# A change to a kernel

A Trainium2 kernel in Tile. Each change is traced through the code before it is run; then its result is given, and at the end why.

## The inputs

From the reference program:

~~~python
kernel_name = 'mk_hybrid_d1_jaxref_r4_ed8cb4'
~~~

The reference program's inputs, by name, type and shape:

~~~text
L0_attn_a_u: float32 [2, 2048, 256]
L0_attn_a_W_in: float32 [1288, 256]
L0_attn_a_conv_w: float32 [768, 4]
L0_attn_a_conv_b: float32 [768]
L0_attn_a_dt_bias: float32 [8]
L0_attn_a_A_log: float32 [8]
L0_attn_a_D: float32 [8]
L0_attn_a_norm_w: float32 [512]
L0_attn_a_W_out: float32 [256, 512]
L0_attn_b_w_qkv: float32 [3072, 256]
L0_attn_b_w_out: float32 [256, 1024]
L0_attn_b_ln_w: float32 [256]
L0_attn_b_ln_b: float32 [256]
L0_ffn_Wr: float32 [8, 256]
L0_ffn_br: float32 [8]
L0_ffn_Wl1: float32 [8, 256, 1024]
L0_ffn_bl1: float32 [8, 1024]
L0_ffn_Wl2: float32 [8, 512, 256]
L0_ffn_bl2: float32 [8, 256]
L0_ffn_biases_N: float32 [8]
~~~

## The kernel

This version passes the check below. Parts that the changes do not touch are left out, as marked.

~~~python
from contextlib import ExitStack
import concourse.bass as bass
import concourse.tile as tile
from concourse import mybir
from concourse.masks import make_identity
from concourse._compat import with_exitstack
F32 = mybir.dt.float32
AF = mybir.ActivationFunctionType
ALU = mybir.AluOpType
AX = mybir.AxisListType
P = 128
DM = 256
KD = DM // P
NB, L = 2, 2048
GT = 4
TG = GT * P
NS = L // TG
EPS = 1e-5
DI = 512
NH, HD = 8, 64
# ... lines 21 to 26 left out
NE, FH = 8, 512
NHT = FH // P
NT = NB * L
TT = 2 * P
NTT = 2 * NT // TT + NE - 1
I32 = mybir.dt.int32
# ... lines 33 to 57 left out
):
    nc = tc.nc
    const = ctx.enter_context(tc.tile_pool(name="const", bufs=1))
    xpool = ctx.enter_context(tc.tile_pool(name="x", bufs=1))
    rt1 = ctx.enter_context(tc.tile_pool(name="rt1", bufs=1))
    rt2 = ctx.enter_context(tc.tile_pool(name="rt2", bufs=2))
    lnp = ctx.enter_context(tc.tile_pool(name="ln", bufs=2))
    ps = ctx.enter_context(tc.tile_pool(name="ps", bufs=2, space=bass.MemoryType.PSUM))
    def bank(tag, name):
        return ps.tile([P, 512], F32, tag=tag, name=name)
    order = [(b, s) for s in range(NS) for b in range(NB)]
    xg = {}
    def flat(ap):
        return ap.rearrange("b l d -> (b l) d")
    def x_rows(ap, b, s):
        r = b * L + s * TG
        return ap[r : r + TG, :].rearrange("(t p) d -> p t d", p=P)
    def load_x(ap, b, s):
        xg[b, s] = xpool.tile([P, GT, DM], F32, tag=f"x{b}{s}", name=f"x{b}{s}")
        nc.sync.dma_start(xg[b, s], x_rows(ap, b, s))
    ident = const.tile([P, P], F32, name="ident")
    make_identity(nc, ident)
    ones = const.tile([P, P], F32, name="ones")
    nc.gpsimd.memset(ones, 1.0)
    tri = const.tile([P, P], F32, name="tri")
    nc.gpsimd.affine_select(
        out=tri, in_=ones, pattern=[[1, P]], compare_op=ALU.is_ge, fill=0.0, base=0, channel_multiplier=-1
    )
    low = const.tile([P, P], F32, name="low")
    nc.gpsimd.affine_select(
        out=low, in_=ones, pattern=[[-1, P]], compare_op=ALU.is_gt, fill=0.0, base=0, channel_multiplier=1
    )
    pair = const.tile([P, P], F32, name="pair")
# ... lines 91 to 93 left out
    before = const.tile([P, NE, NE], F32, name="before")
    nc.gpsimd.affine_select(
        out=before,
        in_=ones[:, : NE * NE].rearrange("p (n m) -> p n m", n=NE),
        pattern=[[1, NE], [-1, NE]],
        compare_op=ALU.is_gt,
# ... lines 100 to 103 left out
    mhalf = const.tile([P, GT], F32, name="mhalf")
    nc.gpsimd.memset(mhalf, -0.5)
    load_x(flat(u), *order[0])
    ssm_w = tc.tile_pool(name="ssm_w", bufs=1)
    ssm_wp = ssm_w.__enter__()
    w_in_sb = ssm_wp.tile([P, KD, w_in.shape[1]], F32, name="w_in_sb")
    nc.sync.dma_start(w_in_sb, w_in.rearrange("(k p) e -> p k e", p=P))
    def load_const(name, shape, src):
        t = const.tile(shape, F32, name=name)
# ... lines 113 to 119 left out
    norm_sb = load_const("norm_sb", [P, DI // P], norm_w)
    for g in order[1:]:
        load_x(flat(u), *g)
    w_out_sb = ssm_wp.tile([P, DI // P, DM], F32, name="w_out_sb")
    nc.sync.dma_start(w_out_sb, w_out.rearrange("(k p) d -> p k d", p=P))
    lnw_sb = load_const("lnw_sb", [P, KD], ln_w)
    lnb_sb = load_const("lnb_sb", [P, KD], ln_b)
    wr_sb = load_const("wr_sb", [P, KD, NE], w_r.rearrange("(k p) n -> p k n", p=P))
    br_sb = load_const("br_sb", [P, NE], b_r.partition_broadcast(P))
    bias_sb = load_const("bias_sb", [P, NE], biases.partition_broadcast(P))
    def count(name, shape, pattern, base=0, mult=0):
        t = const.tile(shape, F32, name=name)
        nc.gpsimd.iota(t, pattern, base=base, channel_multiplier=mult, allow_small_or_imprecise_dtypes=True)
        return t
    region = count("region", [P, NE], [[NT, NE]], base=-1)
    token = count("token", [P, NT // P], [[P, NT // P]], mult=1)
    nth = count("nth", [P, NTT], [[1, NTT]])
    steps = count("steps", [P, NT // TT], [[TT, NT // TT]])
    nr = (NE * NT + TT) // P
    lane = const.tile([P, nr], I32, name="lane")
    nc.gpsimd.iota(lane, [[1, nr]], base=0, channel_multiplier=nr)
    nc.vector.tensor_scalar(lane, lane, P - 1, None, ALU.bitwise_and)
    empty = const.tile([P, nr, 2], F32, name="empty")
    nc.gpsimd.memset(empty, 0.0)
    nc.vector.tensor_scalar(empty[:, :, 0], lane, float(NT), None, ALU.add)
    zero = const.tile([P, DM], F32, name="zero")
    nc.gpsimd.memset(zero, 0.0)
    def layernorm(x, name):
        st = lnp.tile([P, GT, 6], F32, tag="st", name=f"st_{name}")
        mv = lnp.tile([P, GT, 2], F32, tag="mv", name=f"mv_{name}")
        for t in range(GT):
            nc.vector.bn_stats(st[:, t, :], x[:, t, :])
            nc.vector.bn_aggr(mv[:, t, :], st[:, t, :])
        rs = lnp.tile([P, GT], F32, tag="rs", name=f"rs_{name}")
        nc.vector.tensor_scalar(rs, mv[:, :, 1], EPS, None, ALU.add)
        nc.gpsimd.tensor_tensor(rs, rs, mhalf, ALU.pow)
        xn = lnp.tile([P, GT, DM], F32, tag="xn", name=f"xn_{name}")
        for t in range(GT):
            nc.vector.tensor_scalar(
                xn[:, t, :], x[:, t, :], mv[:, t, 0:1], rs[:, t : t + 1], ALU.subtract, ALU.mult
            )
        return xn
    def transpose_group(dst, xn, name, scale=None, bias=None):
        for k in range(KD):
            pt = bank("T", f"pt_{name}_{k}")
            for t in range(GT):
                nc.tensor.transpose(pt[:, t * P : (t + 1) * P], xn[:, t, k * P : (k + 1) * P], ident)
            if scale is None:
                nc.scalar.copy(dst[:, k, :], pt)
            else:
# ... lines 170 to 176 stand in the diff
        nc.vector.tensor_scalar(aneg, aneg, -1.0, None, ALU.mult)
        for k in range(DI // P):
            nc.vector.tensor_scalar(
                w_out_sb[:, k, :], w_out_sb[:, k, :], norm_sb[:, k : k + 1], None, ALU.mult
            )
        tails, state = {}, {}
        for b in range(NB):
            tails[b] = s1.tile([P, NC, KC - 1], F32, tag=f"tail{b}", name=f"tail{b}")
            nc.gpsimd.memset(tails[b], 0.0)
            state[b] = s1.tile([P, DI], F32, tag=f"h{b}", name=f"h{b}")
            nc.gpsimd.memset(state[b], 0.0)
        ZX = DI + NC * P
        def project(b, s):
            nm = f"{b}{s}"
            xn = layernorm(xg[b, s], f"a{nm}")
            xT = s2.tile([P, KD, TG], F32, tag="xT", name=f"xT_{nm}")
            transpose_group(xT, xn, f"a{nm}")
            pd = bank("T", f"pd_{nm}")
            for t in range(GT):
                for k in range(KD):
                    nc.tensor.matmul(
                        pd[:, t * NH : (t + 1) * NH],
                        xT[:, k, t * P : (t + 1) * P],
                        w_in_sb[:, k, ZX : ZX + NH],
                        start=(k == 0),
                        stop=(k == KD - 1),
                    )
            v = s2.tile([P, GT, NH], F32, tag="v", name=f"v_{nm}")
            nc.vector.tensor_tensor(
                v,
                pd[:, : GT * NH].rearrange("p (t h) -> p t h", t=GT),
                dtb.unsqueeze(1).to_broadcast([P, GT, NH]),
                ALU.add,
            )
            sz = s2.tile([P, GT, DI], F32, tag="sz", name=f"sz_{nm}")
            for t in range(GT):
                pz = bank("A", f"pz_{nm}_{t}")
                for k in range(KD):
                    nc.tensor.matmul(
                        pz,
                        xT[:, k, t * P : (t + 1) * P],
                        w_in_sb[:, k, 0:DI],
                        start=(k == 0),
                        stop=(k == KD - 1),
                    )
                nc.scalar.activation(sz[:, t, :], pz, AF.Silu)
            pre = s1.tile([P, NC, KC - 1 + TG], F32, tag="pre", name=f"pre_{nm}")
            xc = s2.tile([P, NC, TG], F32, tag="xc", name=f"xc_{nm}")
            nc.gpsimd.tensor_copy(pre[:, :, 0 : KC - 1], tails[b])
            for c in range(NC):
                pc = bank("A", f"pc_{nm}_{c}")
                for k in range(KD):
# ... lines 229 to 277 left out
            nc.tensor.matmul(pe[:, 0:n], tri, daf, start=True, stop=True)
            nc.tensor.matmul(pe[:, n : 2 * n], ones, daf, start=True, stop=True)
            dec = s2.tile([P, 2, GT, NH], F32, tag="dec", name=f"dec_{nm}")
            nc.scalar.activation(dec.rearrange("p j t h -> p (j t h)"), pe[:, 0 : 2 * n], AF.Exp)
            return dict(sz=sz, xc=xc, dt=dt, da=da, dec=dec)
        def chunk_front(b, s, t, g):
            nm = f"{b}{s}{t}"
            xc, ts = g["xc"], slice(t * P, (t + 1) * P)
            per_head = [P, NH, HD]
            at = s2.tile([P, NH, P], F32, tag="at", name=f"at_{nm}")
            nc.gpsimd.tensor_tensor(
                at,
                tri.unsqueeze(1).to_broadcast([P, NH, P]),
                g["da"][:, t, :].unsqueeze(2).to_broadcast([P, NH, P]),
                ALU.mult,
            )
            atf = at.rearrange("p h i -> p (h i)")
            lt = s2.tile([P, NH, P], F32, tag="lt", name=f"lt_{nm}")
            ltf = lt.rearrange("p h i -> p (h i)")
            for j in range(2):
                pq = bank("B", f"pq_{nm}_{j}")
                nc.tensor.matmul(pq, low, atf[:, j * 512 : (j + 1) * 512], start=True, stop=True)
                nc.scalar.activation(ltf[:, j * 512 : (j + 1) * 512], pq, AF.Exp)
            px = bank("T", f"px_{nm}")
            for c in range(DI // P):
                nc.tensor.transpose(px[:, c * P : (c + 1) * P], xc[:, c, ts], ident)
            pxh = px.rearrange("p (h d) -> p h d", h=NH)
            dtx = s2.tile([P, DI], F32, tag="dtx", name=f"dtx_{nm}")
            dtxh = dtx.rearrange("p (h d) -> p h d", h=NH)
            nc.vector.tensor_tensor(dtxh, pxh, g["dt"][:, t, :].unsqueeze(2).to_broadcast(per_head), ALU.mult)
            xd = s2.tile([P, DI], F32, tag="xd", name=f"xd_{nm}")
            nc.vector.tensor_tensor(
                xd.rearrange("p (h d) -> p h d", h=NH), pxh, dsk.unsqueeze(2).to_broadcast(per_head), ALU.mult
            )
            pb = bank("T", f"pb_{nm}")
            nc.tensor.transpose(pb[:, 0:P], xc[:, 4, ts], ident)
            nc.tensor.matmul(pb[:, P : 2 * P], xc[:, 4, ts], xc[:, 5, ts], start=True, stop=True)
            bt = s2.tile([P, P], F32, tag="bt", name=f"bt_{nm}")
            nc.scalar.copy(bt, pb[:, 0:P])
            gm = s2.tile([P, P], F32, tag="gm", name=f"gm_{nm}")
            nc.vector.tensor_tensor(gm, pb[:, P : 2 * P], tri, ALU.mult)
            wx = s2.tile([P, DI], F32, tag="wx", name=f"wx_{nm}")
            nc.gpsimd.tensor_tensor(
                wx.rearrange("p (h d) -> p h d", h=NH), dtxh, lt[:, :, P - 1 : P].to_broadcast(per_head), ALU.mult
            )
            nc.vector.tensor_tensor(lt, lt, gm.unsqueeze(1).to_broadcast([P, NH, P]), ALU.mult)
            return dict(lt=lt, dtx=dtx, xd=xd, bt=bt, wx=wx)
        def chunk_back(b, s, t, g, f):
            nm = f"{b}{s}{t}"
            ts = slice(t * P, (t + 1) * P)
            per_head = [P, NH, HD]
# ... lines 329 to 335 stand in the diff
                g["dec"][:, 0, t, :].unsqueeze(2).to_broadcast(per_head),
                ALU.mult,
            )
            ph = bank("C", f"ph_{nm}")
            nc.tensor.matmul(ph, f["bt"], f["wx"], start=True, stop=True)
            hh = h.rearrange("p (h d) -> p h d", h=NH)
            nc.gpsimd.tensor_tensor(hh, hh, g["dec"][:, 1, t, :].unsqueeze(2).to_broadcast(per_head), ALU.mult)
            nc.vector.tensor_tensor(h, h, ph, ALU.add)
            pi = bank("C", f"pi_{nm}")
            for i in range(NH):
                nc.tensor.matmul(
                    pi[:, i * HD : (i + 1) * HD],
                    f["lt"][:, i, :],
# ... lines 349 to 352 left out
            nc.gpsimd.tensor_tensor(y, y, f["xd"], ALU.add)
            nc.vector.tensor_tensor(y, y, pi, ALU.add)
            nc.gpsimd.tensor_tensor(y, y, g["sz"][:, t, :], ALU.mult)
            sq = s1.tile([P, DI], F32, tag="sq", name=f"sq_{nm}")
            ss = s2.tile([P, 1], F32, tag="ss", name=f"ss_{nm}")
            nc.scalar.activation(sq, y, AF.Square, accum_out=ss)
            nc.vector.tensor_scalar(ss, ss, 1.0 / DI, EPS, ALU.mult, ALU.add)
            nc.gpsimd.tensor_tensor(ss, ss, mhalf[:, 0:1], ALU.pow)
            pt = bank("T", f"pty_{nm}")
            for c in range(DI // P):
                nc.tensor.transpose(pt[:, c * P : (c + 1) * P], y[:, c * P : (c + 1) * P], ident)
            yt = s2.tile([P, DI], F32, tag="yt", name=f"yt_{nm}")
            nc.scalar.copy(yt, pt)
            po = bank("C", f"po_{nm}")
            for c in range(DI // P):
                nc.tensor.matmul(
                    po[:, 0:DM],
# ... lines 370 to 372 left out
                    stop=(c == DI // P - 1),
                )
            x = xg[b, s][:, t, :]
            nc.vector.scalar_tensor_tensor(x, po[:, 0:DM], ss, x, ALU.mult, ALU.add)
        chunks = [(b, s, t) for b, s in order for t in range(GT)]
        groups = {order[0]: project(*order[0])}
        front = chunk_front(*chunks[0], groups[order[0]])
        for i, (b, s, t) in enumerate(chunks):
            if t == 1:
                j = order.index((b, s)) + 1
                if j < len(order):
                    groups[order[j]] = project(*order[j])
            this = front
            if i + 1 < len(chunks):
# ... lines 387 to 637 stand in the diff
        SCALE = DM ** -0.5
        def attend(s):
            for i in range(2):
                load_x(ffn.acc, i, s)
            xT = []
            for i in range(2):
                x = xg[i, s]
                xl = layernorm(x, f"l{i}{s}")
                nc.gpsimd.tensor_tensor(x, x, xl, ALU.add)
                xn = layernorm(xl, f"m{i}{s}")
                t = a2.tile([P, KD, TG], F32, tag=f"xT{i}", name=f"axT_{i}{s}")
                transpose_group(t, xn, f"m{i}{s}", lnw_sb, lnb_sb)
                xT.append(t)
            xd = a2.tile([P, KD, TG], F32, tag="xdT", name=f"axd_{s}")
            nc.gpsimd.tensor_tensor(xd, xT[0], xT[1], ALU.subtract)
            oT = [a1.tile([P, NA, TG], F32, tag=f"oT{i}", name=f"oT_{i}{s}") for i in range(2)]
            def proj(tag, j, c, src, nm):
                p = bank(tag, nm)
                for k in range(KD):
                    nc.tensor.matmul(
# ... lines 658 to 661 left out
                        stop=(k == KD - 1),
                    )
                return p
            def scores(c):
                nm = f"{s}{c}"
                pk = proj("A", 1, c, xd, f"pk_{nm}")
                kd = a2.tile([P, TG], F32, tag="kd", name=f"kd_{nm}")
                nc.scalar.mul(kd, pk, SCALE)
                qk = []
                for i in range(2):
                    pq = proj("A", 0, c, xT[i], f"pq_{nm}{i}")
                    t = a2.tile([P, TG], F32, tag=f"qk{i}", name=f"qk{i}_{nm}")
                    nc.vector.tensor_tensor(t, pq, kd, ALU.mult)
                    qk.append(t)
                return qk
            def mix(c, qk):
                nm = f"{s}{c}"
                pvd = proj("B", 2, c, xd, f"pvd_{nm}")
                pv1 = proj("B", 2, c, xT[1], f"pv1_{nm}")
                pr = []
                for i in range(2):
                    psc = bank("C", f"psc_{nm}{i}")
                    nc.tensor.matmul(psc, pair, qk[i], start=True, stop=True)
                    t = a2.tile([P, TG], F32, tag=f"pr{i}", name=f"pr{i}_{nm}")
                    nc.scalar.activation(t, psc, AF.Sigmoid)
                    pr.append(t)
                for i in range(2):
                    o = oT[i][:, c, :]
                    nc.vector.tensor_tensor(o, pvd, pr[i], ALU.mult)
                    nc.vector.tensor_tensor(o, pv1, o, ALU.add)
            waiting = None
            for c in range(NA):
                qk = scores(c)
                if waiting is not None:
# ... lines 696 to 698 left out
            for i in range(2):
                for t in range(0, GT, 2):
                    po = bank("T", f"pao_{s}{i}{t}")
                    for j in range(2):
                        for c in range(NA):
                            nc.tensor.matmul(
                                po[:, j * DM : (j + 1) * DM],
                                oT[i][:, c, (t + j) * P : (t + j + 1) * P],
                                w_o_sb[:, c, :],
                                start=(c == 0),
                                stop=(c == NA - 1),
                            )
                    x = xg[i, s][:, t : t + 2, :]
# ... lines 712 to 720 stand in the diff
        for h in range(2):
            r = b * L + h * (L // 2)
            q = nc.sync if h else nc.scalar
            q.dma_start(
                out[b, h * (L // 2) : (h + 1) * (L // 2), :].rearrange("(p r) d -> p (r d)", p=P),
                last.acc[r : r + L // 2, :].rearrange("(p r) d -> p (r d)", p=P),
            )
_OUT = ((NB, L, DM), "float32")
def _laid_out(i):
    import numpy as np
    def a(x):
        return np.ascontiguousarray(np.asarray(x))
    def g(name):
        return np.asarray(i[name])
    def columns(v):
        return a(v.reshape(-1, P).T)
    m, b, f = "L0_attn_a_", "L0_attn_b_", "L0_ffn_"
    return {
        "u": a(g(m + "u")),
        "w_in": a(g(m + "W_in").T),
# ... lines 741 to 746 left out
        "w_out": a(g(m + "W_out").T),
        "w_qkv": a(g(b + "w_qkv").reshape(AH, 3, AD, DM).transpose(3, 1, 0, 2).reshape(DM, 3 * AW)),
        "w_o": a(g(b + "w_out").T),
        "ln_w": columns(g(b + "ln_w")),
        "ln_b": columns(g(b + "ln_b")),
        "w_r": a(g(f + "Wr").T),
        "b_r": a(g(f + "br")),
        "wl1": a(g(f + "Wl1")),
        "bl1": a(g(f + "bl1").reshape(NE, 2 * NHT, P).transpose(2, 0, 1)),
        "wl2": a(g(f + "Wl2")),
        "bl2": a(g(f + "bl2")),
# ... lines 758 to 776 left out
~~~

## The check

Each version is built for the chip and then run in the instruction-level simulator with its race detector on. The run must end, and the outputs must be finite and agree with the reference within bounds. A version can fail by a data race, a semaphore race, a deadlock, NaN or inf, wrong values, a read of memory that it has not written, or a refusal by the build. The simulator fills memory that was never written with NaN and refuses most reads of bytes that still belong to an earlier tile. Tile gives a tile its slot at its first write; tiles of one tag take their slots in the order in which the code first writes them, while other ready work may be reordered; a deadlock over slots is found when the kernel is built.

## Change 1, to the kernel above

~~~diff
--- before.py
+++ after.py
@@ -170,7 +170,264 @@
                 nc.scalar.activation(
                     dst[:, k, :], pt, AF.Identity, bias=bias[:, k : k + 1], scale=scale[:, k : k + 1]
                 )
-    resid = tc.dram_tile([NT + P, DM], F32, name="resid")
+    def apart(i, group, reason):
+        tc.declare_no_dep(i.ins, group=group, reason=reason)
+        tc.add_to_no_dep_group(group, i.ins)
+    class Experts:
+        def __init__(self, name, acc):
+            self.name, self.acc = name, acc
+            self.table = tc.dram_tile([(NE * NT + TT), 2], F32, name=f"table_{name}")
+            self.xnd = tc.dram_tile([NT + P, DM], F32, name=f"xnd_{name}")
+            nc.sync.dma_start(self.table.rearrange("(p r) c -> p r c", p=P), empty)
+            for to in (self.xnd, acc):
+                nc.sync.dma_start(to[NT:, :], zero)
+            self.off = rt2.tile([P, NE], F32, tag=f"off{name}", name=f"off0_{name}")
+            nc.gpsimd.tensor_copy(self.off, region)
+        def prepare(self, b, s):
+            name = self.name
+            nm = f"{name}{b}{s}"
+            x = xg[b, s]
+            nc.sync.dma_start(x_rows(self.acc, b, s), x)
+            xn = layernorm(x, nm)
+            nc.sync.dma_start(x_rows(self.xnd, b, s), xn)
+            xT = rt2.tile([P, KD, TG], F32, tag="rxT", name=f"rxT_{nm}")
+            transpose_group(xT, xn, nm)
+            pr = bank("T", f"pr_{nm}")
+            for t in range(GT):
+                for k in range(KD):
+                    nc.tensor.matmul(
+                        pr[:, t * NE : (t + 1) * NE],
+                        xT[:, k, t * P : (t + 1) * P],
+                        wr_sb[:, k, :],
+                        start=(k == 0),
+                        stop=(k == KD - 1),
+                    )
+            gn, gnn = [P, GT, NE], [P, GT, NE, NE]
+            sc = rt2.tile(gn, F32, tag="sc", name=f"sc_{nm}")
+            nc.vector.tensor_tensor(
+                sc,
+                pr[:, : GT * NE].rearrange("p (t n) -> p t n", t=GT),
+                br_sb.unsqueeze(1).to_broadcast(gn),
+                ALU.add,
+            )
+            se = rt2.tile(gn, F32, tag="se", name=f"se_{nm}")
+            nc.vector.tensor_tensor(se, sc, bias_sb.unsqueeze(1).to_broadcast(gn), ALU.add)
+            gt = rt2.tile(gnn, F32, tag="gt", name=f"gt_{nm}")
+            eq = rt2.tile(gnn, F32, tag="eq", name=f"eq_{nm}")
+            mine = se.unsqueeze(3).to_broadcast(gnn)
+            other = se.unsqueeze(2).to_broadcast(gnn)
+            nc.vector.tensor_tensor(gt, other, mine, ALU.is_gt)
+            nc.vector.tensor_tensor(eq, other, mine, ALU.is_equal)
+            nc.vector.tensor_tensor(eq, eq, before.unsqueeze(1).to_broadcast(gnn), ALU.mult)
+            nc.vector.tensor_tensor(gt, gt, eq, ALU.add)
+            sel = rt2.tile(gn, F32, tag="sel", name=f"sel_{nm}")
+            nc.vector.tensor_reduce(sel, gt, AX.X, ALU.add)
+            nc.vector.tensor_scalar(sel, sel, 1.5, None, ALU.is_lt)
+            pk = bank("T", f"pk_{nm}")
+            n = GT * NE
+            self_ = sel.rearrange("p t n -> p (t n)")
+            nc.tensor.matmul(pk[:, 0:n], tri, self_, start=True, stop=True)
+            nc.tensor.matmul(pk[:, n : 2 * n], ones, self_, start=True, stop=True)
+            offs = rt2.tile(gn, F32, tag="offs", name=f"offs_{nm}")
+            nc.vector.tensor_copy(offs[:, 0, :], self.off)
+            for t in range(GT):
+                if t + 1 < GT:
+                    to = offs[:, t + 1, :]
+                else:
+                    self.off = to = rt2.tile([P, NE], F32, tag=f"off{name}", name=f"off_{nm}")
+                nc.vector.tensor_tensor(to, offs[:, t, :], pk[:, n + t * NE : n + (t + 1) * NE], ALU.add)
+            slot = rt2.tile(gn, F32, tag="slot", name=f"slot_{nm}")
+            nc.vector.tensor_tensor(slot, offs, pk[:, 0:n].rearrange("p (t n) -> p t n", t=GT), ALU.add)
+            nc.vector.tensor_tensor(slot, slot, sel, ALU.mult)
+            hi = rt2.tile([P, GT], F32, tag="hi", name=f"hi_{nm}")
+            lo = rt2.tile([P, GT], F32, tag="lo", name=f"lo_{nm}")
+            nc.vector.tensor_reduce(hi, slot, AX.X, ALU.max)
+            nc.vector.tensor_reduce(lo, slot, AX.X, ALU.add)
+            at = rt2.tile([P, GT, 2], I32, tag="at", name=f"at_{nm}")
+            nc.vector.tensor_tensor(at[:, :, 0], lo, hi, ALU.subtract)
+            nc.vector.tensor_copy(at[:, :, 1], hi)
+            mx = rt2.tile([P, GT], F32, tag="mx", name=f"mx_{nm}")
+            nc.vector.tensor_reduce(mx, sc, AX.X, ALU.max)
+            nc.vector.tensor_tensor(sc, sc, mx.unsqueeze(2).to_broadcast(gn), ALU.subtract)
+            nc.scalar.activation(sc, sc, AF.Exp)
+            w = rt2.tile(gn, F32, tag="w", name=f"w_{nm}")
+            nc.vector.tensor_tensor(w, sel, sc, ALU.mult)
+            nc.vector.tensor_reduce(mx, w, AX.X, ALU.add)
+            nc.vector.reciprocal(mx, mx)
+            nc.vector.tensor_tensor(w, w, mx.unsqueeze(2).to_broadcast(gn), ALU.mult)
+            g0 = (b * NS + s) * GT
+            pay = rt2.tile([P, GT, 2, 2], F32, tag="pay", name=f"pay_{nm}")
+            ids = token[:, g0 : g0 + GT]
+            nc.vector.tensor_copy(pay[:, :, :, 0], ids.unsqueeze(2).to_broadcast([P, GT, 2]))
+            nc.vector.tensor_tensor(slot, slot, hi.unsqueeze(2).to_broadcast(gn), ALU.is_equal)
+            nc.vector.tensor_tensor(slot, slot, w, ALU.mult)
+            nc.vector.tensor_reduce(pay[:, :, 1, 1], slot, AX.X, ALU.add)
+            nc.vector.tensor_tensor(w, w, slot, ALU.subtract)
+            nc.vector.tensor_reduce(pay[:, :, 0, 1], w, AX.X, ALU.add)
+            for t in range(GT):
+                for c in range(2):
+                    i = nc.gpsimd.indirect_dma_start(
+                        out=self.table,
+                        out_offset=bass.IndirectOffsetOnAxis(ap=at[:, t, c : c + 1], axis=0),
+                        in_=pay[:, t, c, :],
+                        in_offset=None,
+                    )
+                    apart(i, f"table_{name}", "slots differ")
+        def plan(self):
+            name = self.name
+            cnt = rt1.tile([P, NE], F32, tag="cnt", name=f"cnt_{name}")
+            nc.vector.tensor_tensor(cnt, self.off, region, ALU.subtract)
+            nk = NT // TT
+            over = rt1.tile([P, NE, nk], F32, tag="over", name=f"over_{name}")
+            nc.vector.tensor_tensor(
+                over,
+                cnt.unsqueeze(2).to_broadcast([P, NE, nk]),
+                steps.unsqueeze(1).to_broadcast([P, NE, nk]),
+                ALU.is_gt,
+            )
+            tiles = rt1.tile([P, NE], F32, tag="tiles", name=f"tiles_{name}")
+            nc.vector.tensor_reduce(tiles, over, AX.X, ALU.add)
+            cum = rt1.tile([P, NE], F32, tag="cum", name=f"cum_{name}")
+            cm = rt1.tile([P, NE, NE], F32, tag="cm", name=f"cm_{name}")
+            nc.vector.tensor_tensor(cm, before, tiles.unsqueeze(1).to_broadcast([P, NE, NE]), ALU.mult)
+            nc.vector.tensor_reduce(cum, cm, AX.X, ALU.add)
+            nc.vector.tensor_tensor(cum, cum, tiles, ALU.add)
+            tn = [P, NTT, NE]
+            past = rt1.tile(tn, F32, tag="past", name=f"past_{name}")
+            nc.vector.tensor_tensor(
+                past, nth.unsqueeze(2).to_broadcast(tn), cum.unsqueeze(1).to_broadcast(tn), ALU.is_ge
+            )
+            e = rt1.tile([P, NTT], F32, tag="e", name=f"e_{name}")
+            nc.vector.tensor_reduce(e, past, AX.X, ALU.add)
+            nc.vector.tensor_tensor(past, past, tiles.unsqueeze(1).to_broadcast(tn), ALU.mult)
+            row = rt1.tile([P, NTT], F32, tag="row", name=f"row_{name}")
+            nc.vector.tensor_reduce(row, past, AX.X, ALU.add)
+            nc.vector.tensor_tensor(row, nth, row, ALU.subtract)
+            nc.vector.tensor_scalar(row, row, float(TT), None, ALU.mult)
+            nc.vector.scalar_tensor_tensor(row, e, float(NT), row, ALU.mult, ALU.add)
+            self.plan_i = rt1.tile([P, 2, NTT], I32, tag="plan", name=f"plan_{name}")
+            nc.vector.tensor_scalar(self.plan_i[:, 0, :], e, float(NE - 1), None, ALU.min)
+            nc.vector.tensor_scalar(self.plan_i[:, 1, :], row, float(NE * NT), None, ALU.min)
+        def run(self):
+            name = self.name
+            with (
+                tc.tile_pool(name=f"ffn2{name}", bufs=2) as f2,
+                tc.tile_pool(name=f"ffn3{name}", bufs=3) as f3,
+                tc.manual_schedule(engines={mybir.EngineType.SP, mybir.EngineType.Pool}),
+            ):
+                def rows(j):
+                    nm = f"{name}{j}"
+                    r = nc.sync.value_load(self.plan_i[0:1, 1, j : j + 1], min_val=0, max_val=NE * NT)
+                    tab = f3.tile([P, 2, 2], F32, tag="tab", name=f"tab_{nm}", bufs=5)
+                    nc.sync.dma_start(tab, self.table[bass.ds(r, TT), :].rearrange("(h p) c -> p h c", p=P))
+                    return tab
+                def load(j, tab):
+                    nm = f"{name}{j}"
+                    e = nc.sync.value_load(self.plan_i[0:1, 0, j : j + 1], min_val=0, max_val=NE - 1)
+                    one = bass.ds(e, 1)
+                    w1 = f3.tile([P, KD, 2 * FH], F32, tag="w1", name=f"w1_{nm}")
+                    nc.sync.dma_start(w1, wl1[one].rearrange("n (k p) f -> p (n k) f", p=P))
+                    w2 = f3.tile([P, NHT, DM], F32, tag="w2", name=f"w2_{nm}")
+                    nc.sync.dma_start(w2, wl2[one].rearrange("n (k p) d -> p (n k) d", p=P))
+                    b1 = f3.tile([P, 2 * NHT], F32, tag="b1", name=f"b1_{nm}")
+                    nc.sync.dma_start(b1, bl1[:, one, :].rearrange("p n j -> p (n j)"))
+                    b2 = f3.tile([P, DM], F32, tag="b2", name=f"b2_{nm}")
+                    nc.sync.dma_start(b2, bl2[one, :].to_broadcast([P, DM]))
+                    ids = f3.tile([P, 2], I32, tag="ids", name=f"ids_{nm}", bufs=6)
+                    nc.vector.tensor_copy(ids, tab[:, :, 0])
+                    xs = f3.tile([P, 2, DM], F32, tag="xs", name=f"xs_{nm}")
+                    return dict(tab=tab, w1=w1, w2=w2, b1=b1, b2=b2, ids=ids, xs=xs)
+                def gather(t, h):
+                    nc.gpsimd.indirect_dma_start(
+                        out=t["xs"][:, h, :],
+                        out_offset=None,
+                        in_=self.xnd,
+                        in_offset=bass.IndirectOffsetOnAxis(ap=t["ids"][:, h : h + 1], axis=0),
+                    )
+                def turn(j, t):
+                    pt = bank("T", f"pxs_{name}{j}")
+                    for k in range(KD):
+                        for h in range(2):
+                            nc.tensor.transpose(
+                                pt[:, k * TT + h * P : k * TT + (h + 1) * P], t["xs"][:, h, k * P : (k + 1) * P], ident
+                            )
+                    xT = f2.tile([P, KD, TT], F32, tag="xT", name=f"xT_{name}{j}")
+                    nc.scalar.copy(xT.rearrange("p k t -> p (k t)"), pt)
+                    t["xT"] = xT
+                def up(j, t):
+                    nm = f"{name}{j}"
+                    gT = f2.tile([P, NHT, TT], F32, tag="gT", name=f"gT_{nm}")
+                    for i in range(NHT):
+                        p = bank("AB"[i % 2], f"pab_{nm}_{i}")
+                        for q, c in ((0, i), (1, NHT + i)):
+                            for k in range(KD):
+                                nc.tensor.matmul(
+                                    p[:, q * TT : (q + 1) * TT],
+                                    t["w1"][:, k, c * P : (c + 1) * P],
+                                    t["xT"][:, k, :],
+                                    start=(k == 0),
+                                    stop=(k == KD - 1),
+                                )
+                        sa = f2.tile([P, TT], F32, tag="sa", name=f"sa_{nm}_{i}", bufs=3)
+                        nc.scalar.activation(sa, p[:, 0:TT], AF.Silu, bias=t["b1"][:, i : i + 1])
+                        nc.vector.scalar_tensor_tensor(
+                            gT[:, i, :], p[:, TT:], t["b1"][:, NHT + i : NHT + i + 1], sa, ALU.add, ALU.mult
+                        )
+                    t["gT"] = gT
+                def down(j, t, then):
+                    nm = f"{name}{j}"
+                    po = bank("C", f"pf_{nm}")
+                    y = f2.tile([P, 2, DM], F32, tag="y", name=f"y_{nm}", bufs=4)
+                    for h in range(2):
+                        for i in range(NHT):
+                            nc.tensor.matmul(
+                                po[:, h * DM : (h + 1) * DM],
+                                t["gT"][:, i, h * P : (h + 1) * P],
+                                t["w2"][:, i, :],
+                                start=(i == 0),
+                                stop=(i == NHT - 1),
+                            )
+                    for h in range(2):
+                        g = t["tab"][:, h, 1:2]
+                        nc.scalar.mul(y[:, h, :], t["b2"], g)
+                        nc.vector.scalar_tensor_tensor(
+                            y[:, h, :], po[:, h * DM : (h + 1) * DM], g, y[:, h, :], ALU.mult, ALU.add
+                        )
+                    for h in range(2):
+                        if then is not None:
+                            gather(then, h)
+                        i = nc.gpsimd.indirect_dma_start(
+                            out=self.acc,
+                            out_offset=bass.IndirectOffsetOnAxis(ap=t["ids"][:, h : h + 1], axis=0),
+                            in_=y[:, h, :],
+                            in_offset=None,
+                            compute_op=ALU.add,
+                        )
+                        if then is not None:
+                            apart(i, f"add_{nm}", "tokens differ")
+                ahead = 2
+                tabs = {j: rows(j) for j in range(ahead + 1)}
+                ts = {j: load(j, tabs.pop(j)) for j in range(ahead)}
+                for j in range(ahead):
+                    for h in range(2):
+                        gather(ts[j], h)
+                turn(0, ts[0])
+                for j in range(NTT):
+                    if j + ahead + 1 < NTT:
+                        tabs[j + ahead + 1] = rows(j + ahead + 1)
+                    if j + ahead < NTT:
+                        ts[j + ahead] = load(j + ahead, tabs.pop(j + ahead))
+                    up(j, ts[j])
+                    if j + 1 < NTT:
+                        turn(j + 1, ts[j + 1])
+                    if j:
+                        down(j - 1, ts.pop(j - 1), ts.get(j + ahead))
+                    else:
+                        for h in range(2):
+                            gather(ts[ahead], h)
+                down(NTT - 1, ts.pop(NTT - 1), None)
+    ffn = Experts("f", tc.dram_tile([NT + P, DM], F32, name="resid"))
+    last = Experts("g", tc.dram_tile([NT + P, DM], F32, name="final"))
     with tc.tile_pool(name="ssm1", bufs=1) as s1, tc.tile_pool(name="ssm2", bufs=2) as s2:
         aneg = s1.tile([P, NH], F32, name="aneg")
         nc.scalar.activation(aneg, alog, AF.Exp)
@@ -329,7 +586,7 @@
             h = state[b]
             py = bank("C", f"py_{nm}")
             nc.tensor.matmul(py, g["xc"][:, 5, ts], h, start=True, stop=True)
-            y = s2.tile([P, DI], F32, tag="y", name=f"y_{nm}")
+            y = s2.tile([P, DI], F32, tag="y", name=f"y_{nm}", bufs=4)
             nc.vector.tensor_tensor(
                 y.rearrange("p (h d) -> p h d", h=NH),
                 py.rearrange("p (h d) -> p h d", h=NH),
@@ -387,251 +644,14 @@
                 nb, ns, nt = chunks[i + 1]
                 front = chunk_front(nb, ns, nt, groups[nb, ns])
             chunk_back(b, s, t, groups[b, s], this)
+            if t == GT - 1:
+                ffn.prepare(b, s)
     ssm_w.__exit__(None, None, None)
-    class Experts:
-        def __init__(self, name, acc):
-            self.name, self.acc = name, acc
-            self.table = tc.dram_tile([(NE * NT + TT), 2], F32, name=f"table_{name}")
-            self.xnd = tc.dram_tile([NT + P, DM], F32, name=f"xnd_{name}")
-            nc.sync.dma_start(self.table.rearrange("(p r) c -> p r c", p=P), empty)
-            for to in (self.xnd, acc):
-                nc.sync.dma_start(to[NT:, :], zero)
-            self.off = rt2.tile([P, NE], F32, tag="off", name=f"off0_{name}")
-            nc.gpsimd.tensor_copy(self.off, region)
-        def prepare(self, b, s):
-            name = self.name
-            nm = f"{name}{b}{s}"
-            x = xg[b, s]
-            nc.sync.dma_start(x_rows(self.acc, b, s), x)
-            xn = layernorm(x, nm)
-            nc.sync.dma_start(x_rows(self.xnd, b, s), xn)
-            xT = rt2.tile([P, KD, TG], F32, tag="rxT", name=f"rxT_{nm}")
-            transpose_group(xT, xn, nm)
-            pr = bank("T", f"pr_{nm}")
-            for t in range(GT):
-                for k in range(KD):
-                    nc.tensor.matmul(
-                        pr[:, t * NE : (t + 1) * NE],
-                        xT[:, k, t * P : (t + 1) * P],
-                        wr_sb[:, k, :],
-                        start=(k == 0),
-                        stop=(k == KD - 1),
-                    )
-            gn, gnn = [P, GT, NE], [P, GT, NE, NE]
-            sc = rt2.tile(gn, F32, tag="sc", name=f"sc_{nm}")
-            nc.vector.tensor_tensor(
-                sc,
-                pr[:, : GT * NE].rearrange("p (t n) -> p t n", t=GT),
-                br_sb.unsqueeze(1).to_broadcast(gn),
-                ALU.add,
-            )
-            se = rt2.tile(gn, F32, tag="se", name=f"se_{nm}")
-            nc.vector.tensor_tensor(se, sc, bias_sb.unsqueeze(1).to_broadcast(gn), ALU.add)
-            gt = rt2.tile(gnn, F32, tag="gt", name=f"gt_{nm}")
-            eq = rt2.tile(gnn, F32, tag="eq", name=f"eq_{nm}")
-            mine = se.unsqueeze(3).to_broadcast(gnn)
-            other = se.unsqueeze(2).to_broadcast(gnn)
-            nc.vector.tensor_tensor(gt, other, mine, ALU.is_gt)
-            nc.vector.tensor_tensor(eq, other, mine, ALU.is_equal)
-            nc.vector.tensor_tensor(eq, eq, before.unsqueeze(1).to_broadcast(gnn), ALU.mult)
-            nc.vector.tensor_tensor(gt, gt, eq, ALU.add)
-            sel = rt2.tile(gn, F32, tag="sel", name=f"sel_{nm}")
-            nc.vector.tensor_reduce(sel, gt, AX.X, ALU.add)
-            nc.vector.tensor_scalar(sel, sel, 1.5, None, ALU.is_lt)
-            pk = bank("T", f"pk_{nm}")
-            n = GT * NE
-            self_ = sel.rearrange("p t n -> p (t n)")
-            nc.tensor.matmul(pk[:, 0:n], tri, self_, start=True, stop=True)
-            nc.tensor.matmul(pk[:, n : 2 * n], ones, self_, start=True, stop=True)
-            offs = rt2.tile(gn, F32, tag="offs", name=f"offs_{nm}")
-            nc.vector.tensor_copy(offs[:, 0, :], self.off)
-            for t in range(GT):
-                if t + 1 < GT:
-                    to = offs[:, t + 1, :]
-                else:
-                    self.off = to = rt2.tile([P, NE], F32, tag="off", name=f"off_{nm}")
-                nc.vector.tensor_tensor(to, offs[:, t, :], pk[:, n + t * NE : n + (t + 1) * NE], ALU.add)
-            slot = rt2.tile(gn, F32, tag="slot", name=f"slot_{nm}")
-            nc.vector.tensor_tensor(slot, offs, pk[:, 0:n].rearrange("p (t n) -> p t n", t=GT), ALU.add)
-            nc.vector.tensor_tensor(slot, slot, sel, ALU.mult)
-            hi = rt2.tile([P, GT], F32, tag="hi", name=f"hi_{nm}")
-            lo = rt2.tile([P, GT], F32, tag="lo", name=f"lo_{nm}")
-            nc.vector.tensor_reduce(hi, slot, AX.X, ALU.max)
-            nc.vector.tensor_reduce(lo, slot, AX.X, ALU.add)
-            at = rt2.tile([P, GT, 2], I32, tag="at", name=f"at_{nm}")
-            nc.vector.tensor_tensor(at[:, :, 0], lo, hi, ALU.subtract)
-            nc.vector.tensor_copy(at[:, :, 1], hi)
-            mx = rt2.tile([P, GT], F32, tag="mx", name=f"mx_{nm}")
-            nc.vector.tensor_reduce(mx, sc, AX.X, ALU.max)
-            nc.vector.tensor_tensor(sc, sc, mx.unsqueeze(2).to_broadcast(gn), ALU.subtract)
-            nc.scalar.activation(sc, sc, AF.Exp)
-            w = rt2.tile(gn, F32, tag="w", name=f"w_{nm}")
-            nc.vector.tensor_tensor(w, sel, sc, ALU.mult)
-            nc.vector.tensor_reduce(mx, w, AX.X, ALU.add)
-            nc.vector.reciprocal(mx, mx)
-            nc.vector.tensor_tensor(w, w, mx.unsqueeze(2).to_broadcast(gn), ALU.mult)
-            g0 = (b * NS + s) * GT
-            pay = rt2.tile([P, GT, 2, 2], F32, tag="pay", name=f"pay_{nm}")
-            ids = token[:, g0 : g0 + GT]
-            nc.vector.tensor_copy(pay[:, :, :, 0], ids.unsqueeze(2).to_broadcast([P, GT, 2]))
-            nc.vector.tensor_tensor(slot, slot, hi.unsqueeze(2).to_broadcast(gn), ALU.is_equal)
-            nc.vector.tensor_tensor(slot, slot, w, ALU.mult)
-            nc.vector.tensor_reduce(pay[:, :, 1, 1], slot, AX.X, ALU.add)
-            nc.vector.tensor_tensor(w, w, slot, ALU.subtract)
-            nc.vector.tensor_reduce(pay[:, :, 0, 1], w, AX.X, ALU.add)
-            for t in range(GT):
-                for c in range(2):
-                    nc.gpsimd.indirect_dma_start(
-                        out=self.table,
-                        out_offset=bass.IndirectOffsetOnAxis(ap=at[:, t, c : c + 1], axis=0),
-                        in_=pay[:, t, c, :],
-                        in_offset=None,
-                    )
-        def plan(self):
-            name = self.name
-            cnt = rt1.tile([P, NE], F32, tag="cnt", name=f"cnt_{name}")
-            nc.vector.tensor_tensor(cnt, self.off, region, ALU.subtract)
-            nk = NT // TT
-            over = rt1.tile([P, NE, nk], F32, tag="over", name=f"over_{name}")
-            nc.vector.tensor_tensor(
-                over,
-                cnt.unsqueeze(2).to_broadcast([P, NE, nk]),
-                steps.unsqueeze(1).to_broadcast([P, NE, nk]),
-                ALU.is_gt,
-            )
-            tiles = rt1.tile([P, NE], F32, tag="tiles", name=f"tiles_{name}")
-            nc.vector.tensor_reduce(tiles, over, AX.X, ALU.add)
-            cum = rt1.tile([P, NE], F32, tag="cum", name=f"cum_{name}")
-            cm = rt1.tile([P, NE, NE], F32, tag="cm", name=f"cm_{name}")
-            nc.vector.tensor_tensor(cm, before, tiles.unsqueeze(1).to_broadcast([P, NE, NE]), ALU.mult)
-            nc.vector.tensor_reduce(cum, cm, AX.X, ALU.add)
-            nc.vector.tensor_tensor(cum, cum, tiles, ALU.add)
-            tn = [P, NTT, NE]
-            past = rt1.tile(tn, F32, tag="past", name=f"past_{name}")
-            nc.vector.tensor_tensor(
-                past, nth.unsqueeze(2).to_broadcast(tn), cum.unsqueeze(1).to_broadcast(tn), ALU.is_ge
-            )
-            e = rt1.tile([P, NTT], F32, tag="e", name=f"e_{name}")
-            nc.vector.tensor_reduce(e, past, AX.X, ALU.add)
-            nc.vector.tensor_tensor(past, past, tiles.unsqueeze(1).to_broadcast(tn), ALU.mult)
-            row = rt1.tile([P, NTT], F32, tag="row", name=f"row_{name}")
-            nc.vector.tensor_reduce(row, past, AX.X, ALU.add)
-            nc.vector.tensor_tensor(row, nth, row, ALU.subtract)
-            nc.vector.tensor_scalar(row, row, float(TT), None, ALU.mult)
-            nc.vector.scalar_tensor_tensor(row, e, float(NT), row, ALU.mult, ALU.add)
-            self.plan_i = rt1.tile([P, 2, NTT], I32, tag="plan", name=f"plan_{name}")
-            nc.vector.tensor_scalar(self.plan_i[:, 0, :], e, float(NE - 1), None, ALU.min)
-            nc.vector.tensor_scalar(self.plan_i[:, 1, :], row, float(NE * NT), None, ALU.min)
-        def run(self):
-            name = self.name
-            with (
-                tc.tile_pool(name=f"ffn2{name}", bufs=2) as f2,
-                tc.tile_pool(name=f"ffn3{name}", bufs=3) as f3,
-                tc.manual_schedule(engines={mybir.EngineType.SP}),
-            ):
-                def load(j):
-                    nm = f"{name}{j}"
-                    e = nc.sync.value_load(self.plan_i[0:1, 0, j : j + 1], min_val=0, max_val=NE - 1)
-                    r = nc.sync.value_load(self.plan_i[0:1, 1, j : j + 1], min_val=0, max_val=NE * NT)
-                    tab = f3.tile([P, 2, 2], F32, tag="tab", name=f"tab_{nm}")
-                    nc.sync.dma_start(tab, self.table[bass.ds(r, TT), :].rearrange("(h p) c -> p h c", p=P))
-                    one = bass.ds(e, 1)
-                    w1 = f3.tile([P, KD, 2 * FH], F32, tag="w1", name=f"w1_{nm}")
-                    nc.sync.dma_start(w1, wl1[one].rearrange("n (k p) f -> p (n k) f", p=P))
-                    w2 = f3.tile([P, NHT, DM], F32, tag="w2", name=f"w2_{nm}")
-                    nc.sync.dma_start(w2, wl2[one].rearrange("n (k p) d -> p (n k) d", p=P))
-                    b1 = f3.tile([P, 2 * NHT], F32, tag="b1", name=f"b1_{nm}")
-                    nc.sync.dma_start(b1, bl1[:, one, :].rearrange("p n j -> p (n j)"))
-                    b2 = f3.tile([P, DM], F32, tag="b2", name=f"b2_{nm}")
-                    nc.sync.dma_start(b2, bl2[one, :].to_broadcast([P, DM]))
-                    ids = f3.tile([P, 2], I32, tag="ids", name=f"ids_{nm}")
-                    nc.vector.tensor_copy(ids, tab[:, :, 0])
-                    xs = f3.tile([P, 2, DM], F32, tag="xs", name=f"xs_{nm}")
-                    for h in range(2):
-                        nc.gpsimd.indirect_dma_start(
-                            out=xs[:, h, :],
-                            out_offset=None,
-                            in_=self.xnd,
-                            in_offset=bass.IndirectOffsetOnAxis(ap=ids[:, h : h + 1], axis=0),
-                        )
-                    return dict(tab=tab, w1=w1, w2=w2, b1=b1, b2=b2, ids=ids, xs=xs)
-                def turn(j, t):
-                    pt = bank("T", f"pxs_{name}{j}")
-                    for k in range(KD):
-                        for h in range(2):
-                            nc.tensor.transpose(
-                                pt[:, k * TT + h * P : k * TT + (h + 1) * P], t["xs"][:, h, k * P : (k + 1) * P], ident
-                            )
-                    xT = f2.tile([P, KD, TT], F32, tag="xT", name=f"xT_{name}{j}")
-                    nc.scalar.copy(xT.rearrange("p k t -> p (k t)"), pt)
-                    t["xT"] = xT
-                def up(j, t):
-                    nm = f"{name}{j}"
-                    gT = f2.tile([P, NHT, TT], F32, tag="gT", name=f"gT_{nm}")
-                    for i in range(NHT):
-                        p = bank("AB"[i % 2], f"pab_{nm}_{i}")
-                        for q, c in ((0, i), (1, NHT + i)):
-                            for k in range(KD):
-                                nc.tensor.matmul(
-                                    p[:, q * TT : (q + 1) * TT],
-                                    t["w1"][:, k, c * P : (c + 1) * P],
-                                    t["xT"][:, k, :],
-                                    start=(k == 0),
-                                    stop=(k == KD - 1),
-                                )
-                        sa = f2.tile([P, TT], F32, tag="sa", name=f"sa_{nm}_{i}", bufs=3)
-                        nc.scalar.activation(sa, p[:, 0:TT], AF.Silu, bias=t["b1"][:, i : i + 1])
-                        nc.vector.scalar_tensor_tensor(
-                            gT[:, i, :], p[:, TT:], t["b1"][:, NHT + i : NHT + i + 1], sa, ALU.add, ALU.mult
-                        )
-                    t["gT"] = gT
-                def down(j, t):
-                    nm = f"{name}{j}"
-                    po = bank("C", f"pf_{nm}")
-                    y = f2.tile([P, 2, DM], F32, tag="y", name=f"y_{nm}")
-                    for h in range(2):
-                        for i in range(NHT):
-                            nc.tensor.matmul(
-                                po[:, h * DM : (h + 1) * DM],
-                                t["gT"][:, i, h * P : (h + 1) * P],
-                                t["w2"][:, i, :],
-                                start=(i == 0),
-                                stop=(i == NHT - 1),
-                            )
-                    for h in range(2):
-                        g = t["tab"][:, h, 1:2]
-                        nc.scalar.mul(y[:, h, :], t["b2"], g)
-                        nc.vector.scalar_tensor_tensor(
-                            y[:, h, :], po[:, h * DM : (h + 1) * DM], g, y[:, h, :], ALU.mult, ALU.add
-                        )
-                    for h in range(2):
-                        nc.gpsimd.indirect_dma_start(
-                            out=self.acc,
-                            out_offset=bass.IndirectOffsetOnAxis(ap=t["ids"][:, h : h + 1], axis=0),
-                            in_=y[:, h, :],
-                            in_offset=None,
-                            compute_op=ALU.add,
-                        )
-                ahead = 2
-                ts = {j: load(j) for j in range(ahead)}
-                turn(0, ts[0])
-                for j in range(NTT):
-                    if j + ahead < NTT:
-                        ts[j + ahead] = load(j + ahead)
-                    up(j, ts[j])
-                    if j + 1 < NTT:
-                        turn(j + 1, ts[j + 1])
-                    if j:
-                        down(j - 1, ts.pop(j - 1))
-                down(NTT - 1, ts.pop(NTT - 1))
     attw = ctx.enter_context(tc.tile_pool(name="attw", bufs=1))
     w_qkv_sb = attw.tile([P, KD, 3, AW], F32, name="w_qkv_sb")
     w_o_sb = attw.tile([P, NA, DM], F32, name="w_o_sb")
     nc.sync.dma_start(w_qkv_sb.rearrange("p k j e -> p k (j e)"), w_qkv.rearrange("(k p) e -> p k e", p=P))
     nc.sync.dma_start(w_o_sb, w_o.rearrange("(k p) d -> p k d", p=P))
-    ffn = Experts("f", resid)
-    for g in order:
-        ffn.prepare(*g)
     ffn.plan()
     ffn.run()
     with tc.tile_pool(name="att1", bufs=1) as a1, tc.tile_pool(name="att2", bufs=2) as a2:
@@ -712,9 +732,8 @@
                     nc.vector.tensor_tensor(x, po.rearrange("p (t d) -> p t d", t=2), x, ALU.add)
         for s in range(NS):
             attend(s)
-    last = Experts("g", tc.dram_tile([NT + P, DM], F32, name="final"))
-    for g in order:
-        last.prepare(*g)
+            for b in range(NB):
+                last.prepare(b, s)
     last.plan()
     last.run()
     for b in range(NB):
~~~

### Trace

**Step 1, hunks in order.**
- Hunk 1 removes `resid = tc.dram_tile(...)`, adds `apart`, and moves `Experts` ahead of the SSM code. Tag `off` becomes `off{name}`. The table scatters get `apart(i, f"table_{name}", "slots differ")`.
- Inside `run`, the manual schedule covers SP and Pool. `rows` is split from `load`, `gather` is split out, and `tab` has 5 buffers, `ids` 6 and `y` 4. `down` takes `then`, places gathers between the accumulate DMAs, and calls `apart(i, f"add_{nm}", "tokens differ")` when `then` is not None. `ffn` and `last` are both built here.
- Hunk 2 gives the SSM tag `y` 4 buffers.
- Hunk 3 calls `ffn.prepare(b, s)` after each group's last chunk and removes the old class, construction and prepare loop.
- Hunk 4 calls `last.prepare(b, s)` after each `attend(s)`, and removes the later construction and loop.

**Step 2, are all names and bytes present at the earlier place?** `__init__` reads `empty`, `zero` and `region`, all written above the class. `prepare` reads `wr_sb`, `br_sb`, `bias_sb`, `before`, `tri`, `ones` and `token`, all made before it; the closing lines of `before` are left out. `wl1` and the other weights are kernel arguments. The table is filled by `nc.sync.dma_start(self.table.rearrange(...), empty)`, and rows NT onward of `xnd` and `acc` by `zero`. No read precedes its writer.

**Step 3, does `prepare` see finished rows?** For group (0,0), chunks t=0..3 each end with `scalar_tensor_tensor(x, po[:, 0:DM], ss, x, ...)`. After t=3 the new call reads the whole `xg[0, 0]`. The next group's `project` was issued at t=1 and reads another tile. The last group (1,3) follows the same pattern. In attention, `attend(s)` finishes both batches of s before `last.prepare(0, s)` and `(1, s)`, so nothing later changes those tiles.

**Step 4, do the counters survive interleaving?** Both objects are built before either prepares. With `off{name}`, `offf` rotates over two slots while `off0_g` keeps one slot of `offg` until attention. A shared `off` would have pinned a slot; the separate tag closes that. Every `ffn.prepare` precedes `ffn.plan()`, which reads the last `self.off`. The group order of `last` differs from none that matters: s outer, b inner, and `g0` comes from (b, s).

**Step 5, PSUM and space.** Tags T, A, B and C, two banks each, fill eight banks as before; `prepare` uses only T. SSM `y` grows by two slots of 512×4 bytes, 4 KiB, and FFN `y` by two slots of 2 KiB, 4 KiB. `tab` and `ids` add bytes only. The total cannot be formed, as pieces of the SSM section are left out.

**Step 6, can the SP and Pool orders lock?** SP first issues rows 0,1,2 and loads 0,1. At j=0 it issues rows(3) and load(2); at j=1 rows(4) and load(3). `w1_3` needs `w1_0` freed by `up(0)`, and `w2_3` needs `down(0)`'s matmuls; neither needs a later SP instruction. Tabs 0 to 4 occupy five slots. At j=2, rows(5) needs tab 0, last read by `down(0)`'s `nc.scalar.mul` and its neighbour.

On Pool, gathers for 0 and 1 come first, then those of 2. At j=1 `gather(ts[3], 0)` needs the xs slot of tile 0, freed by `turn(0)`, and `ids_3`, copied from a tab requested one trip earlier. Then add(0, h0), gather h1 and add(0, h1) follow. A middle trip, j=20, has tabs 19..23 and gather 22 against xs 19, already turned. At j=37 and after, no loads remain. No cycle is found.

**Step 7, are the table scatters disjoint?** `slot` is a running rank plus `region` base e·4096−1, so each selected (token, expert) has its own row. `hi` and `lo` minus `hi` are different experts' slots. The printed arithmetic supports "slots differ". The initial fill is not in the group, so its dependence remains. How the builder collects all members of the group for the later `self.table[bass.ds(r, TT), :]` read is not shown.

**Step 8, do the tokens of two halves differ?** Real tokens of one expert do. The padding must be computed. `nr = (8*4096+256)/128 = 258`; lane is p·258+r, the table row number; `bitwise_and` with P − 1 = 127 gives row mod 128, and `empty[:, :, 0]` holds 4096 + row mod 128. Tile starts are e·4096 + k·256, multiples of 256. Thus padding at local row i of h=0 and local row i+128 of h=1 carries the same id, 4096+i. `acc` has only NT + P rows, so there is nowhere for them to differ.

Take an expert whose last tile has 50 tokens. Half 0 has ids 4146..4223 in lanes 50..127; half 1 has 4096..4223. Seventy-eight rows of `acc` are touched by both accumulating DMAs. A remainder of 1 to 127 produces this overlap; 128 to 255 does not.

**Step 9, does something else order those two DMAs?** Both are Pool `indirect_dma_start`, with `gather(then, 1)` between. The gather reads `xnd` and writes xs, and supplies no wait on add h0. The Trainium skill's DMA page says DMAs through one engine and queue are not ordered in their writes, and only the completion semaphore orders them. It also says an accumulate reads and later writes its destination with nothing holding the bytes, and asks for a wait on the earlier DMA. `apart` declares that dependence away.

**Step 10, does `then is not None` protect the padded tiles?** NTT = 32+7 = 39. At trip j, `down(j-1, ..., ts.get(j+2))` has a `then` for j=1..36, so tiles 0..35 are apart; tiles 36, 37 and 38 keep their order. Trailing all-padding tiles at 36..38 are safe. Last tiles of experts 0 through most of the others sit before 36 and are not. With eight experts and two FFNs, and remainders decided by routing, at least one remainder from 1 to 127 is very likely. If fewer than 36 tiles are used, an entire padding tile also falls in the unordered range, with all 128 ids shared.

**Step 11, what harm results?** `empty[:, :, 1]` is zero, so padding adds zero to rows NT onward, which are not output. Values stay right; only the unordered overlap counts, and the check runs with a race detector.

**Step 12, forecast.** Slots, tags, order and data close. The fault expected first is an unordered read-modify-write of the padding rows of `acc`, within one partly filled tile. The doubt is whether the detector resolves indirect addresses and treats declared groups or zero additions leniently. A data race is the likelier outcome.

Verdict before the run: it fails with a data race (chance of passing: 42 in 100).

### Result

The version failed with a data race.

~~~text
RaceCondition: Single-core race (core 0)
READ(resid_155) without proper synchronization with prior op WRITE(resid_155) that updates DMASW7_49 to 208, but this READ only waited on DMASW7_49 >= 192. Both are SDMA packets (numbered per (queue, engine) ring, over the whole run, in the order their producers registered them): prior is packet #103 on SWDGE queue 0 (qPoolDynamic) engine 0; current is packet #105 on SWDGE queue 0 (qPoolDynamic) engine 0: same ring (engine 0), but no packet from #103 up to (not including) #105 carries DMB, and a bit on the later packet itself orders nothing before it. Remedy: DMB on the earlier packet (or one  [cut]
Prior Instruction I-5461 :  PL DMACopy wait:S[DVE_49]>=1167 out=[dt.float32@resid_155_set:[[256, 4224], [1, 256]]] in=[dt.float32@y_f8_5443_set:[[512, 128], [1, 256]], dt.int32@ids_f8_5108_set:[[2, 128], [1, 1]], R[Pool_last_index_5459]] queue=qPoolDynamic mode=Copy oob_is_err=True cce_op=AluOpType.add single_packet=False ant_dge_precooked=False  update:S[DMASW7_49]+=16
Current Instruction I-5467 :  PL DMACopy wait:S[DVE_49]>=1168 out=[dt.float32@resid_155_set:[[256, 4224], [1, 256]]] in=[dt.float32@y_f8_5443_set+256:[[512, 128], [1, 256]], dt.int32@ids_f8_5108_set+1:[[2, 128], [1, 1]], R[Pool_last_index_5465]] queue=qPoolDynamic mode=Copy oob_is_err=True cce_op=AluOpType.add single_packet=False ant_dge_precooked=False  update:S[DMASW1_49]+=16
~~~

## Trying a fix

Steps 8 to 10 found it: I-5461 and I-5467 add y_f8's two halves into resid, through ids_f8 columns 0 and 1, in group add_f8. The mask P - 1 repeats padding ids. Padding needs TT distinct rows, so "tokens differ" holds and the halves can stay apart.

~~~diff
--- before.py
+++ after.py
@@ -139,5 +139,5 @@
     lane = const.tile([P, nr], I32, name="lane")
     nc.gpsimd.iota(lane, [[1, nr]], base=0, channel_multiplier=nr)
-    nc.vector.tensor_scalar(lane, lane, P - 1, None, ALU.bitwise_and)
+    nc.vector.tensor_scalar(lane, lane, TT - 1, None, ALU.bitwise_and)
     empty = const.tile([P, nr, 2], F32, name="empty")
     nc.gpsimd.memset(empty, 0.0)
@@ -178,8 +178,9 @@
             self.name, self.acc = name, acc
             self.table = tc.dram_tile([(NE * NT + TT), 2], F32, name=f"table_{name}")
-            self.xnd = tc.dram_tile([NT + P, DM], F32, name=f"xnd_{name}")
+            self.xnd = tc.dram_tile([NT + TT, DM], F32, name=f"xnd_{name}")
             nc.sync.dma_start(self.table.rearrange("(p r) c -> p r c", p=P), empty)
             for to in (self.xnd, acc):
-                nc.sync.dma_start(to[NT:, :], zero)
+                for r in range(NT, NT + TT, P):
+                    nc.sync.dma_start(to[r : r + P, :], zero)
             self.off = rt2.tile([P, NE], F32, tag=f"off{name}", name=f"off0_{name}")
             nc.gpsimd.tensor_copy(self.off, region)
@@ -427,6 +428,6 @@
                             gather(ts[ahead], h)
                 down(NTT - 1, ts.pop(NTT - 1), None)
-    ffn = Experts("f", tc.dram_tile([NT + P, DM], F32, name="resid"))
-    last = Experts("g", tc.dram_tile([NT + P, DM], F32, name="final"))
+    ffn = Experts("f", tc.dram_tile([NT + TT, DM], F32, name="resid"))
+    last = Experts("g", tc.dram_tile([NT + TT, DM], F32, name="final"))
     with tc.tile_pool(name="ssm1", bufs=1) as s1, tc.tile_pool(name="ssm2", bufs=2) as s2:
         aneg = s1.tile([P, NH], F32, name="aneg")
~~~

Tiles start at multiples of 256, so a mask of 255 gives every padding row of a tile its own id, 4096 to 4351. xnd, resid and final hold those rows, and two fills zero them. SBUF does not grow. Different tiles keep separate groups. The remaining risk is a hidden fault after tile 8 or in the second FFN, such as a dependence lost between groups; a pass is likelier. Chance of passing: 80 in 100.

The patched version passed the check.

The run confirms the cause, and the patch cures the fault: all padding ids in a tile differ, so "tokens differ" is true and both halves stay unordered. No part of the change and no overlap is given up; `xnd`, `resid` and `final` take 128 more rows per tensor. The shared class mends `last` too. The larger fills were not tested alone, and the patched version was not run on a chip.

## Why change 1 failed

The deciding rule, from the Trainium skill's DMA page and the message, is that one ring does not order a later accumulate's read after an earlier write. The starting kernel had the same mask but no `apart`, so Tile kept the dependence and the second half waited. The ids of the failing tile are not printed, but by the code it has 1 to 127 tokens. Real tokens of one tile differ, so its halves can share only padding ids, and half 0 holds padding only below 128 tokens. Two experts for each of 4096 tokens use at least 32 tiles of 256, and the tiles in use come first, so tile 8 is not empty.

Only the checker objects: the shared rows are padding, each addend is `y` scaled by a table weight of 0, the rows start at zero, and no output or gather reads them. This follows from the code; not run on a chip.

The trace in hindsight. Steps 8 to 10 decided it, and they hold: the padding ids modulo 128, the dependence declared away, and `then is not None` covering tiles 0..35. Recounted: nr is 258; 50 tokens leave 78 shared rows; `then` exists for j=1..36; loads end at j=36. Tile 8 lies in the predicted range. The result and the patched version, which keeps `apart` and changes only the padding ids, rows and fills, settle the doubt of step 12: the detector follows indirect ids despite the group, and zero addends earn no leniency. Step 10's "very likely" remainder rested on unseen routing, and tile 8 bears it out. Steps 2 and 5 noted left-out lines, and step 7 left the builder's handling of group members open; the patched version, which keeps that group, passed the simulator.

To carry over. When indirect DMAs that write or add into one tensor are declared independent because their indices differ, compute the indices of padding entries too, for every pair in the declared group, not only those of real tokens.
